# A change to a kernel

A Trainium2 kernel in raw Bass. Each change is traced through the code before it is run; then its result is given, and at the end why.

## The inputs

From the reference program:

~~~python
kernel_name = 'mk_flamingo_gated_d1_seqx_r4_0bcec6'
~~~

The reference program's inputs, by name, type and shape:

~~~text
x: float32 [2, 512, 1024]
ctx_4096: float32 [2, 1024, 1024]
g_xattn: float32 [1]
g_ffn: float32 [1]
L0_xattn_x1_scale: float32 [1]
L0_xattn_x1_zp: float32 [1]
L0_xattn_x2_scale: float32 [1]
L0_xattn_x2_zp: float32 [1]
L0_ffn_W_base: float32 [1024, 1024]
L0_ffn_b_base: float32 [1024]
L0_ffn_W_gate: float32 [8, 1024]
L0_ffn_W_thr: float32 [1024]
L0_ffn_b_thr: float32 [1]
L0_ffn_A_w: float32 [8, 16, 1024]
L0_ffn_B_w: float32 [8, 1024, 16]
~~~

## The kernel

This version passes the check below. Parts that the changes do not touch are left out, as marked.

~~~python
from contextlib import ExitStack
import concourse.bass as bass
from concourse import mybir
# ... lines 4 to 9 stand in the diff
P = 128
ROUND = 12582912.0
QMAX = 255.0
CENTRE = 128.0
EPS = 1e-5
SCALING = 2.0
MAX_THRESHOLD = 0.125
def gated_block(nc, x, ctx_in, g_x, g_f, x1_scale, x1_zp, x2_scale, x2_zp,
                W_base, b_base, W_gate, W_thr, b_thr, A_w, B_w, out):
    B, S, D = x.shape
    O = W_base.shape[0]
    E, R, _ = A_w.shape
    assert E * R == P and O == D
    KT = D // P
    MT = S // P
    T = B * MT
    H = 512
    NH = D // H
    KH = KT // NH
    CPH = KT // 2
    CPB = NH * CPH
# ... lines 31 to 36 stand in the diff
    WH = O // P // NH
    chunks = [("ctx", c) for c in range(CPB)] + [("A", 0), ("gates", 0)]
    chunks += [("W", o) for o in range(O // P)] + [("B", 0)]
# ... lines 40 to 54 stand in the diff
            flips += [("q1", MT), ("q1", MT + 1)]
    flip_no = {key: n for n, key in enumerate(flips)}
# ... lines 57 to 65 stand in the diff
        before_in_bank[key] = last_in_bank.get(i)
        last_in_bank[i] = key
    copies = [k for k in flips if k[0] == "q1"]
    reads = [k for k in flips if k[0] != "q1"]
    split_keys = [k for k in reads if k[0] not in ("rows", "cols")]
    copy_no = {key: n for n, key in enumerate(copies)}
    read_no = {key: n for n, key in enumerate(reads)}
    split_no = {key: n for n, key in enumerate(split_keys)}
    works = [("q", t) for t in range(MT)] + [("n", 0), ("n", 1), ("q", MT), ("q", MT + 1), ("n", 2)]
    works += [("q", MT + 2), ("q", MT + 3)] + [("n", t) for t in range(3, T)]
    work_no = {key: n for n, key in enumerate(works)}
    es = ExitStack()
    with es:
        def sb(name, shape, dt=F32):
            return es.enter_context(nc.sbuf_tensor(name, shape, dt))
        def sem(name):
            return es.enter_context(nc.semaphore(name))
        xs = sb("xs", [P, T, D])
        q2 = sb("q2", [P, KT, D], BF16)
        ring = sb("ring", [P, NS, 2 * H])
        work = sb("work", [P, NW, D])
        q1 = sb("q1", [P, 2, D], BF16)
        q1T = sb("q1T", [P, KT, S], BF16)
        WTh = sb("WTh", [P, KT, WC], F32R)
        WTl = sb("WTl", [P, KT, WC], F32R)
        BTh = sb("BTh", [P, O], F32R)
        BTl = sb("BTl", [P, O], F32R)
        lnTh = sb("lnTh", [P, 2, D], F32R)
        lnTl = sb("lnTl", [P, 2, D], F32R)
        hw = sb("hw", [P, P])
        hwTh = sb("hwTh", [P, P], F32R)
        hwTl = sb("hwTl", [P, P], F32R)
        colbc = sb("colbc", [P, D])
# ... lines 99 to 105 stand in the diff
        st = sb("st", [P, 2, T, 2, 6])
        mv = sb("mv", [P, 2, T, 2])
        cf = sb("cf", [P, 2, T, 5])
        rt = sb("rt", [P, T])
        gt = sb("gt", [P, 2, 64])
        bank = [es.enter_context(nc.psum_tensor(f"bank{i}", [P, H], F32)) for i in range(8)]
        S1, Z1, S2, Z2, GX, GF, BT_ = [prm[:, i:i + 1] for i in range(7)]
        (R1, R2, TGX, TGF, SS, CA, D1, D1C, RROW, BROW, NBT, Z1D, D2) = [con[:, i:i + 1] for i in range(13)]
        s_scales = sem("s_scales")
        s_param = sem("s_param")
        s_recip = sem("s_recip")
        s_bias = sem("s_bias")
        x_loaded = [sem(f"x_loaded{t}") for t in range(T)]
        slot_loaded = [sem(f"slot_loaded{s}") for s in range(NS)]
        s_ident = sem("s_ident")
        pool_step = sem("pool_step")
        dve_step = sem("dve_step")
        act_step = sem("act_step")
        s_tanh = sem("s_tanh")
        s_const = sem("s_const")
        moments = [sem("ln1_moments"), sem("ln2_moments")]
        coefs = [sem("ln1_coefs"), sem("ln2_coefs")]
        q1_affine = sem("q1_affine")
        q1_ready = sem("q1_ready")
        ctx_affine = sem("ctx_affine")
# ... lines 131 to 136 stand in the diff
        x1_part = sem("x1_part")
        x1_ready = sem("x1_ready")
        row_added = sem("row_added")
        ln_ready = sem("ln_ready")
        g_ready = sem("g_ready")
        max_ready = sem("max_ready")
# ... lines 143 to 154 stand in the diff
        def source(key):
            kind, n = key
            dst = ring[:, slot_of[key], :]
            if kind == "ctx":
                b, h, k2 = n // CPB, n % CPB // CPH, n % CPH
                src = ctx_in[b, 2 * k2 * P:2 * (k2 + 1) * P, h * H:(h + 1) * H].rearrange("(k p) n -> p k n", p=P)
                return dst.rearrange("p (k n) -> p k n", k=2), src
            if kind == "A":
                return dst, A_w.rearrange("e r d -> (e r) d")
            if kind == "W":
                return dst, W_base[n * P:(n + 1) * P, :]
            if kind == "B":
# ... lines 167 to 169 left out
        def _(sp):
            def load_x(t):
                b, m = t // MT, t % MT
                sp.dma_start(xs[:, t, :], x[b, m * P:(m + 1) * P, :]).then_inc(x_loaded[t], 16)
            def load(n):
                key = chunks[n]
                if n >= NS:
                    old = chunks[n - NS]
                    if old[0] == "ctx":
                        sp.wait_ge(q2_ready, old[1] + 1)
                    elif old[0] == "B":
                        sp.wait_ge(b_regrouped, 1)
                    else:
                        last = (old[0], old[1], 0 if old[0] == "gates" else 1)
                        sp.wait_ge(flipped, flip_no[last] + 1)
                s = slot_of[key]
                if key[0] == "gates":
                    sp.dma_start(ring[0:E, s, :], W_gate).then_inc(slot_loaded[s], 16)
                    sp.dma_start(ring[E:E + 1, s, :], W_thr.rearrange("(a d) -> a d", a=1)).then_inc(gates_loaded, 16)
                else:
                    dst, src = source(key)
                    sp.dma_start(dst, src).then_inc(slot_loaded[s], 16)
            for t in range(MT):
                load_x(t)
            n_first = len(chunks) - CPB
            for n in range(n_first):
                if n == CPB:
                    sp.dma_start(tb[:, :], b_base.rearrange("(a d) -> a d", a=1).to_broadcast([P, O])).then_inc(s_bias, 16)
                load(n)
            for t in range(MT, T):
                load_x(t)
            for n in range(n_first, len(chunks)):
                load(n)
# ... lines 203 to 221 stand in the diff
                return src[:, :], lnTh[:, j, cols], lnTl[:, j, cols]
            if kind == "B":
                v = [t_[:, :].rearrange("k (p j) -> k j p", j=8)[:, 4 * i:4 * i + 4, :] for t_ in (BTh, BTl)]
                return src[:, :].rearrange("k (j p) -> k j p", j=4), v[0], v[1]
            if kind == "gates":
                s = src[:, 0:KT * 16].rearrange("p (k c) -> p k c", k=KT)[:, :, 0:E + 1]
                return s, WTh[:, :, P:G], WTl[:, :, P:G]
            c0 = 0 if kind == "A" else GP + n * P
            s = src[:, :].rearrange("p (k c) -> p k c", k=KH)
            return s, WTh[:, i * KH:(i + 1) * KH, c0:c0 + P], WTl[:, i * KH:(i + 1) * KH, c0:c0 + P]
        def prod_bank(h, m):
            return ((3, 4, 5, 0), (3, 4, 1, 2))[h][m]
        @block.gpsimd
        def _(pool):
            n_step = [0]
            def link(ins):
# ... lines 238 to 248 stand in the diff
                nc.gpsimd.memset(WTl[:, :, G:GP].bitcast(F32), 0.0).then_inc(s_ident, 1)
            def ln_coefs(i, t):
                pool.wait_ge(moments[i], t + 1)
                mean, var = mv[:, i, t, 0:1], mv[:, i, t, 1:2]
                ve, y, c, scale, bias = [cf[:, i, t, n:n + 1] for n in range(5)]
                link(nc.gpsimd.tensor_scalar(ve, var, EPS, None, ALU.add))
                link(nc.gpsimd.tensor_tensor(scale if i else y, ve, mhalf[:, :], ALU.pow))
                if i == 0:
                    link(nc.gpsimd.tensor_tensor(scale, y, R1, ALU.mult))
                    link(nc.gpsimd.tensor_tensor(c, mean, scale, ALU.mult))
                    nc.gpsimd.tensor_tensor(bias, Z1, c, ALU.subtract).then_inc(coefs[i], 1)
# ... lines 260 to 265 stand in the diff
                pool.wait_ge(x1_part, (b * NH + h) * MT + m + 1)
                part = xs[:, b * MT + m, h * H:(h + 1) * H]
                nc.gpsimd.tensor_tensor(part, part, colbc[:, h * H:(h + 1) * H], ALU.add).then_inc(x1_ready, 1)
            def after_product(b):
                for m in range(MT):
                    add_columns(b, 0, m)
                for m in range(MT):
                    add_columns(b, 1, m)
                    if m:
                        ln_coefs(1, b * MT + m - 1)
                ln_coefs(1, b * MT + MT - 1)
            def add_bias(t):
                pool.wait_ge(row_added, t + 1)
                nc.gpsimd.tensor_tensor(xs[:, t, :], xs[:, t, :], tb[:, :], ALU.add).then_inc(xb_ready, 1)
            pool.wait_ge(s_scales, 4 * 16)
# ... lines 281 to 286 stand in the diff
                if t == 0:
# ... lines 288 to 300 stand in the diff
                    kind, t = works[n - NW]
                    if kind == "q":
                        act.wait_ge(q1_ready, t + 1)
                    else:
                        act.wait_ge(flipped, flip_no["ln", t, 1] + 1)
                return work[:, n % NW, :]
            def affine_q1(t):
                w = work_free(("q", t))
                act.wait_ge(coefs[0], t + 1)
                nc.scalar.activation(w, xs[:, t, :], ACT.Identity, bias=cf[:, 0, t, 4:5],
# ... lines 311 to 315 left out
            def add_row_term(t):
                if t % MT == 0:
                    act.wait_ge(flip_read, read_no["rows", t // MT] + 1)
                act.wait_ge(ln_ready, t + 1)
                nc.scalar.activation(xs[:, t, :], xs[:, t, :], ACT.Identity, bias=rt[:, t:t + 1],
                                     scale=1.0).then_inc(row_added, 1)
            def copy_q1T(t):
                m = t % MT
                act.wait_ge(flipped, flip_no["q1", t] + 1)
                if t >= MT and m == 0:
                    act.wait_ge(prod_ready, NH * MT)
                nc.scalar.copy(q1T[:, :, m * P:(m + 1) * P],
                               bank[flip_bank_of["q1", t]][:, :].bitcast(BF16).rearrange("p (k c) -> p k c", k=KT)
                               ).then_inc(q1T_copied, 1)
# ... lines 330 to 336 stand in the diff
                w = work_free(("n", t))
                act.wait_ge(coefs[1], t + 1)
                nc.scalar.activation(w, xs[:, t, :], ACT.Identity, bias=cf[:, 1, t, 4:5],
                                     scale=cf[:, 1, t, 3:4]).then_inc(ln_ready, 1)
            def gate_exps(t):
                j = t % 2
                g = bank[3 * j]
                act.wait_ge(g_ready, t + 1)
                act.wait_ge(max_ready, t + 1)
# ... lines 346 to 357 stand in the diff
            for c in range(CPH):
                affine_ctx(c)
                copy_q1T(c)
            for c in range(CPH, CPB):
                affine_ctx(c)
# ... lines 363 to 372 stand in the diff
            for t in range(T):
# ... lines 374 to 384 stand in the diff
                    nc.scalar.copy(colbc[:, :].rearrange("p (j e r) -> p e j r", j=8, e=E),
                                   ring[:, slot_of["B", 0], :].rearrange("p (e j r) -> p e j r", e=E, j=8)
# ... lines 387 to 397 stand in the diff
                    split_hi(("ln", t + 1, 0))
                    split_hi(("ln", t + 1, 1))
                if t + 3 == A1_AFTER:
                    affine_q1(MT)
                    affine_q1(MT + 1)
                if t + 2 == A1_AFTER:
                    for c in range(CPB, CPB + 2):
                        affine_ctx(c)
                    copy_q1T(MT)
# ... lines 407 to 409 left out
                    for c in range(CPB + 2, CPB + 5):
                        affine_ctx(c)
                if t + 1 == A1_AFTER:
                    for c in range(CPB + 5, 2 * CPB):
                        affine_ctx(c)
        @block.vector
        def _(dve):
            n_step = [0]
            def link(ins):
                n_step[0] += 1
                ins.then_inc(dve_step, 1)
                dve.wait_ge(dve_step, n_step[0])
            def ln_moments(i, t):
                if i == 0:
                    dve.wait_ge(x_loaded[t], 16)
                for h in range(NH):
                    if i == 1:
                        b, m = t // MT, t % MT
                        dve.wait_ge(x1_ready, (b * NH + h) * MT + m + 1)
                    ins = nc.vector.bn_stats(st[:, i, t, h, :], xs[:, t, h * H:(h + 1) * H])
                    ins.then_inc(dve_step, 1)
                    n_step[0] += 1
                dve.wait_ge(dve_step, n_step[0])
                nc.vector.bn_aggr(mv[:, i, t, :], st[:, i, t, :, :].rearrange("p a b -> p (a b)")).then_inc(moments[i], 1)
            def round_q1(t):
                dve.wait_ge(q1_affine, t + 1)
                w = work[:, work_no["q", t] % NW, :]
                link(nc.vector.tensor_scalar(w, w, QMAX, 0.0, ALU.min, ALU.max))
                if t >= 2:
                    dve.wait_ge(flipped, flip_no["q1", t - 2] + 1)
                nc.vector.tensor_scalar(q1[:, t % 2, :], w, ROUND, ROUND + CENTRE,
                                        ALU.add, ALU.subtract).then_inc(q1_ready, 1)
            def round_ctx(c):
                b, h, k2 = c // CPB, c % CPB // CPH, c % CPH
                dve.wait_ge(ctx_affine, c + 1)
# ... lines 445 to 451 stand in the diff
                                        ROUND, ROUND + CENTRE, ALU.add, ALU.subtract).then_inc(q2_ready, 1)
            def row_term(b):
                dve.wait_ge(flipped, flip_no["rows", b] + 1)
                nc.vector.tensor_scalar(rt[:, b * MT:(b + 1) * MT], bank[flip_bank_of["rows", b]][:, 0:MT], RROW, BROW,
                                        ALU.mult, ALU.add).then_inc(flip_read, 1)
            def col_term(b, h):
                dve.wait_ge(flipped, flip_no["cols", b, h] + 1)
                if b:
# ... lines 460 to 467 stand in the diff
                    nc.vector.scalar_tensor_tensor(out=part, in0=bank[prod_bank(h, m)][:, :], scalar=CA, in1=part,
                                                   op0=ALU.mult, op1=ALU.add).then_inc(x1_part, 1)
            def split_lo(key):
                dve.wait_ge(flip_hi, split_no[key] + 1)
                src, hi, lo = split_views(key)
                nc.vector.tensor_tensor(lo, src, hi.bitcast(F32), ALU.subtract).then_inc(flip_read, 1)
            def gate_max(t):
                j = t % 2
                dve.wait_ge(g_ready, t + 1)
                link(nc.vector.tensor_reduce(gt[:, j, 0:1], bank[3 * j][:, P:P + E], AX.X, ALU.max))
                nc.vector.tensor_scalar(gt[:, j, 1:2], gt[:, j, 0:1], -1.0, None, ALU.mult).then_inc(max_ready, 1)
            def gate_weights(t):
# ... lines 480 to 482 left out
                link(nc.vector.tensor_scalar(g[:, 3:4], g[:, 2:3], 1.0, None, ALU.add))
                link(nc.vector.reciprocal(g[:, 5:7], g[:, 3:5]))
                link(nc.vector.tensor_scalar(g[:, 7:8], g[:, 5:6], MAX_THRESHOLD, None, ALU.mult))
                link(nc.vector.tensor_scalar(g[:, 16:16 + E], g[:, 8:8 + E], g[:, 6:7], g[:, 7:8],
                                             ALU.mult, ALU.subtract))
                link(nc.vector.tensor_scalar(g[:, 24:24 + E], g[:, 16:16 + E], 0.0, 0.0, ALU.max, ALU.add,
                                             accum_out=g[:, 32:33]))
                link(nc.vector.tensor_scalar(g[:, 33:34], g[:, 32:33], 0.0, g[:, 32:33], ALU.is_equal, ALU.add))
                link(nc.vector.reciprocal(g[:, 34:35], g[:, 33:34]))
# ... lines 492 to 515 stand in the diff
            nc.vector.reciprocal(R2, S2).then_inc(s_recip, 1)
            for t in range(1, MT):
                ln_moments(0, t)
            round_q1(0)
            round_q1(1)
            round_ctx(0)
            round_q1(2)
            round_q1(3)
            round_ctx(1)
            round_ctx(2)
            link(nc.vector.tensor_scalar(D1, Z1, -1.0, CENTRE, ALU.mult, ALU.add))
            link(nc.vector.tensor_scalar(D2, Z2, -1.0, CENTRE, ALU.mult, ALU.add))
            link(nc.vector.tensor_tensor(SS, S1, S2, ALU.mult))
# ... lines 529 to 531 left out
            round_ctx(6)
            round_ctx(7)
            dve.wait_ge(s_param, 3 * 16)
            dve.wait_ge(s_tanh, 2)
            link(nc.vector.tensor_tensor(CA, SS, TGX, ALU.mult))
            link(nc.vector.tensor_tensor(D1C, CA, D1, ALU.mult))
            link(nc.vector.tensor_tensor(RROW, CA, D2, ALU.mult))
            link(nc.vector.tensor_tensor(Z1D, RROW, D1, ALU.mult))
# ... lines 540 to 574 stand in the diff
                if t + 3 == A1_AFTER:
                    for m in range(MT, T):
                        ln_moments(0, m)
                if t + 2 == A1_AFTER:
                    round_q1(MT)
                    round_q1(MT + 1)
                    for c in range(CPB, CPB + 2):
                        round_ctx(c)
                    round_q1(MT + 2)
                    round_q1(MT + 3)
                    round_ctx(CPB + 2)
                if t + 1 == A1_AFTER:
                    for c in range(CPB + 3, CPB + 8):
                        round_ctx(c)
# ... lines 589 to 596 stand in the diff
        @block.tensor
        def _(pe):
            mm = nc.tensor.matmul
            def flip_bank(key):
                old = before_in_bank[key]
                if old and old in copy_no:
                    pe.wait_ge(q1T_copied, copy_no[old] + 1)
                elif old:
                    pe.wait_ge(flip_read, read_no[old] + 1)
                return bank[flip_bank_of[key]]
            def flip_q1(t):
                pe.wait_ge(q1_ready, t + 1)
                pb = flip_bank(("q1", t))[:, :].bitcast(BF16)
                for k in range(KT):
                    ins = nc.tensor.transpose(pb[:, k * P:(k + 1) * P], q1[:, t % 2, k * P:(k + 1) * P], idb[:, :])
                ins.then_inc(flipped, 1)
            def row_sums(b):
                pe.wait_ge(q1T_copied, (b + 1) * MT)
                pb = flip_bank(("rows", b))
                for m in range(MT):
                    for k in range(KT):
# ... lines 618 to 631 stand in the diff
                        ins = mm(bank[prod_bank(h, m)][:, :], q1T[:, k, m * P:(m + 1) * P],
# ... lines 633 to 638 stand in the diff
                if i == 0:
                    arrived(pe, (kind, n))
                for k in range(KH):
                    ins = nc.tensor.transpose(pb[:, k * P:(k + 1) * P], s[:, (i * KH + k) * P:(i * KH + k + 1) * P],
                                              idf[:, :])
                ins.then_inc(flipped, 1)
            def flip_gates():
                arrived(pe, ("gates", 0))
                pe.wait_ge(gates_loaded, 16)
                pb = flip_bank(("gates", 0, 0))
                for k in range(KT):
                    ins = nc.tensor.transpose(pb[:, k * 16:k * 16 + E + 1],
                                              ring[0:E + 1, slot_of["gates", 0], k * P:(k + 1) * P],
                                              idf[0:E + 1, 0:E + 1])
                ins.then_inc(flipped, 1)
            def flip_B(i):
                pb = flip_bank(("B", 0, i))
                pe.wait_ge(b_regrouped, 1)
                for j in range(4):
                    ins = nc.tensor.transpose(pb[:, j * P:(j + 1) * P], colbc[:, (4 * i + j) * P:(4 * i + j + 1) * P],
                                              idf[:, :])
                ins.then_inc(flipped, 1)
            def flip_ln(t):
                pe.wait_ge(ln_ready, t + 1)
                s = work[:, work_no["n", t] % NW, :]
                for i in range(NH):
                    pb = flip_bank(("ln", t, i))
                    for k in range(KH):
# ... lines 667 to 748 stand in the diff
                moe(t)
_INS = ['x', 'ctx_4096', 'g_xattn', 'g_ffn', 'L0_xattn_x1_scale', 'L0_xattn_x1_zp', 'L0_xattn_x2_scale',
        'L0_xattn_x2_zp', 'L0_ffn_W_base', 'L0_ffn_b_base', 'L0_ffn_W_gate', 'L0_ffn_W_thr', 'L0_ffn_b_thr',
        'L0_ffn_A_w', 'L0_ffn_B_w']
def kernel(**inputs):
    import numpy as _np
    import concourse.bacc as _bacc
    from concourse import mybir as _mybir
# ... lines 757 to 759 left out
    for name in _INS:
        a = _np.ascontiguousarray(inputs[name])
        arrays[f"in_{name}_dram"] = a
        args.append(nc.dram_tensor(f"in_{name}_dram", a.shape, _mybir.dt.from_np(a.dtype), kind="ExternalInput").ap())
    shape = inputs['x'].shape
    args.append(nc.dram_tensor("out_0_dram", shape, _mybir.dt.float32, kind="ExternalOutput").ap())
# ... lines 766 to 768 left out
~~~

## The check

Each version is built for the chip and then run in the instruction-level simulator with its race detector on. The run must end, and the outputs must be finite and agree with the reference within bounds. A version can fail by a data race, a semaphore race, a deadlock, NaN or inf, wrong values, a read of memory that it has not written, or a refusal by the build. The simulator fills memory that was never written with NaN and refuses most reads of bytes that still belong to an earlier tile.

## Change 1, to the kernel above

~~~diff
--- before.py
+++ after.py
@@ -4,6 +4,7 @@
 F32 = mybir.dt.float32
 F32R = mybir.dt.float32r
 BF16 = mybir.dt.bfloat16
+FP16 = mybir.dt.float16
 ALU = mybir.AluOpType
 ACT = mybir.ActivationFunctionType
 AX = mybir.AxisListType
@@ -31,6 +32,10 @@
     G = P + E + 1
     GP = G + G % 2
     WC = GP + O
+    NP = 3
+    step = -(-WC // (2 * NP)) * 2
+    piece = [(i * step, min((i + 1) * step, WC)) for i in range(NP)]
+    outp = [(max(GP - a, 0), max(a - GP, 0), b - max(a, GP)) for a, b in piece]
     NS = 6
     NW = 3
     A1_AFTER = 3
@@ -40,15 +45,16 @@
     chunks += [("ctx", c) for c in range(CPB, B * CPB)]
     slot_of = {key: n % NS for n, key in enumerate(chunks)}
     turn_of = {key: n // NS + 1 for n, key in enumerate(chunks)}
-    flips = [("q1", t) for t in range(MT)] + [("rows", 0), ("cols", 0, 0), ("cols", 0, 1)]
+    flips = [("q1", t) for t in range(MT)] + [("rows", 0), ("cols", 0, 0)]
     early = [("A", 0, 0), ("A", 0, 1), ("gates", 0, 0)] + [("W", o, i) for o in range(WH) for i in range(NH)]
     late = [("W", o, i) for o in range(WH, O // P) for i in range(NH)] + [("B", 0, 0), ("B", 0, 1)]
-    flips += early + [("ln", 0, 0), ("ln", 0, 1)] + late
+    flips += early + [("cols", 0, 1)] + late[:6] + [("ln", 0, 0), ("ln", 0, 1)] + late[6:]
     for t in range(T):
         if t == A1_AFTER:
             flips += [("rows", 1), ("cols", 1, 0), ("cols", 1, 1)]
         if t + 1 == A1_AFTER:
             flips += [("q1", MT + 2), ("q1", MT + 3)]
+        flips += [("hw", t, 0)]
         if t + 1 < T:
             flips += [("ln", t + 1, 0), ("ln", t + 1, 1)]
         if t + 2 == A1_AFTER:
@@ -57,9 +63,9 @@
     flip_bank_of, before_in_bank, last_in_bank = {}, {}, {}
     for n, key in enumerate(flips):
         if key in early:
-            i = (6, 7, 3, 4, 5, 0, 1, 2)[early.index(key) % 8]
+            i = (7, 5, 0)[early.index(key) % 3]
         elif key in late:
-            i = (3, 4, 5, 6, 7)[late.index(key) % 5]
+            i = (5, 6, 7, 0, 5, 6, 7, 5, 6, 7)[late.index(key)]
         else:
             i = 6 + sum(k not in early and k not in late for k in flips[:n]) % 2
         flip_bank_of[key] = i
@@ -99,7 +105,9 @@
         tb = sb("tb", [P, O])
         idf = sb("idf", [P, P])
         idb = sb("idb", [P, P], BF16)
-        ones_b = sb("ones_b", [P, P], BF16)
+        ones_b = sb("ones_b", [P, 2], BF16)
+        ones_h = sb("ones_h", [P, P], FP16)
+        colacc = sb("colacc", [P, H], FP16)
         mhalf = sb("mhalf", [P, 1])
         prm = sb("prm", [P, 8])
         con = sb("con", [P, 16])
@@ -131,6 +139,7 @@
         q2_ready = sem("q2_ready")
         flipped = sem("flipped")
         flip_hi = sem("flip_hi")
+        col_added = sem("col_added")
         flip_read = sem("flip_read")
         q1T_copied = sem("q1T_copied")
         prod_ready = sem("prod_ready")
@@ -143,12 +152,9 @@
         exp_ready = sem("exp_ready")
         hw_ready = sem("hw_ready")
         b_regrouped = sem("b_regrouped")
-        hw_flipped = sem("hw_flipped")
-        hw_hi = sem("hw_hi")
-        hw_lo = sem("hw_lo")
-        base_half = sem("base_half")
+        base_part = sem("base_part")
         xb_ready = sem("xb_ready")
-        out_half = sem("out_half")
+        out_part = sem("out_part")
         gates_loaded = sem("gates_loaded")
         s_stored = sem("s_stored")
         block = es.enter_context(nc.Block())
@@ -203,19 +209,20 @@
             for t in range(T):
                 b, m = t // MT, t % MT
                 if t < T - 1:
-                    sp.wait_ge(out_half, NH * (t + 1))
+                    sp.wait_ge(out_part, NP * (t + 1))
                     sp.dma_start(out[b, m * P:(m + 1) * P, :], xs[:, t, :]).then_inc(s_stored, 16)
                 else:
-                    for h in range(NH):
-                        sp.wait_ge(out_half, NH * t + h + 1)
-                        sp.dma_start(out[b, m * P:(m + 1) * P, h * H:(h + 1) * H],
-                                     xs[:, t, h * H:(h + 1) * H]).then_inc(s_stored, 16)
-            sp.wait_ge(s_stored, 16 * (T - 1 + NH))
+                    for i, (_, c, n) in enumerate(outp):
+                        sp.wait_ge(out_part, NP * t + i + 1)
+                        sp.dma_start(out[b, m * P:(m + 1) * P, c:c + n], xs[:, t, c:c + n]).then_inc(s_stored, 16)
+            sp.wait_ge(s_stored, 16 * (T - 1 + NP))
         def arrived(eng, key):
             eng.wait_ge(slot_loaded[slot_of[key]], 16 * turn_of[key])
         def split_views(key):
             kind, n, i = key
             src = bank[flip_bank_of[key]]
+            if kind == "hw":
+                return src[:, 0:P], hwTh[:, :], hwTl[:, :]
             if kind == "ln":
                 j = n % 2
                 cols = slice(i * H, (i + 1) * H)
@@ -238,11 +245,15 @@
                 n_step[0] += 1
                 ins.then_inc(pool_step, 1)
                 pool.wait_ge(pool_step, n_step[0])
+            for i, p in enumerate((x1_scale, x1_zp, x2_scale, x2_zp)):
+                pool.dma_start(prm[:, i:i + 1], p.rearrange("(a d) -> a d", a=1).to_broadcast([P, 1])
+                               ).then_inc(s_scales, 16)
             link(nc.gpsimd.memset(idf[:, :], 0.0))
             link(nc.gpsimd.affine_select(out=idf[:, :], in_=idf[:, :], compare_op=ALU.not_equal, fill=1.0,
                                          base=0, pattern=[[-1, P]], channel_multiplier=1))
             nc.gpsimd.tensor_copy(idb[:, :], idf[:, :]).then_inc(s_ident, 1)
             nc.gpsimd.memset(ones_b[:, :], 1.0).then_inc(s_ident, 1)
+            nc.gpsimd.memset(ones_h[:, :], 1.0).then_inc(s_ident, 1)
             link(nc.gpsimd.memset(mhalf[:, :], -0.5))
             if GP > G:
                 nc.gpsimd.memset(WTh[:, :, G:GP].bitcast(F32), 0.0).then_inc(s_ident, 1)
@@ -260,6 +271,21 @@
                 else:
                     link(nc.gpsimd.tensor_tensor(c, mean, scale, ALU.mult))
                     nc.gpsimd.tensor_scalar(bias, c, -1.0, None, ALU.mult).then_inc(coefs[i], 1)
+            n_add = [0]
+            def sum_k(c):
+                b, h, k2 = c // CPB, c % CPB // CPH, c % CPH
+                pool.wait_ge(q2_ready, c + 1)
+                tiles = [q2[:, 2 * k2 + i, h * H:(h + 1) * H] for i in range(2)]
+                if k2 == 0:
+                    if c:
+                        pool.wait_ge(flipped, flip_no["cols", (c - 1) // CPB, (c - 1) % CPB // CPH] + 1)
+                    nc.gpsimd.tensor_tensor(colacc[:, :], tiles[0], tiles[1], ALU.add).then_inc(col_added, 1)
+                    n_add[0] += 1
+                else:
+                    for tile in tiles:
+                        pool.wait_ge(col_added, n_add[0])
+                        nc.gpsimd.tensor_tensor(colacc[:, :], colacc[:, :], tile, ALU.add).then_inc(col_added, 1)
+                        n_add[0] += 1
             def add_columns(b, h, m):
                 if m == 0:
                     pool.wait_ge(flip_read, read_no["cols", b, h] + 1)
@@ -281,6 +307,8 @@
             pool.wait_ge(s_recip, 1)
             for m in range(MT):
                 ln_coefs(0, m)
+            for c in range(CPB):
+                sum_k(c)
             after_product(0)
             pool.wait_ge(s_const, 2)
             for t in range(T):
@@ -288,13 +316,15 @@
                     for m in range(MT, T):
                         ln_coefs(0, m)
                 if t == A1_AFTER:
+                    for c in range(CPB, 2 * CPB):
+                        sum_k(c)
                     after_product(1)
                 add_bias(t)
         @block.scalar
         def _(act):
-            for i, p in enumerate((x1_scale, x1_zp, x2_scale, x2_zp, g_x, g_f, b_thr)):
-                act.dma_start(prm[:, i:i + 1], p.rearrange("(a d) -> a d", a=1).to_broadcast([P, 1])
-                              ).then_inc(s_scales if i < 4 else s_param, 16)
+            for i, p in enumerate((g_x, g_f, b_thr)):
+                act.dma_start(prm[:, 4 + i:5 + i], p.rearrange("(a d) -> a d", a=1).to_broadcast([P, 1])
+                              ).then_inc(s_param, 16)
             def work_free(key):
                 n = work_no[key]
                 if n >= NW:
@@ -330,7 +360,9 @@
             def split_hi(key):
                 act.wait_ge(flipped, flip_no[key] + 1)
                 if key[0] == "ln" and key[1] >= 2:
-                    act.wait_ge(base_half, NH * (key[1] - 1))
+                    act.wait_ge(base_part, NP * (key[1] - 1))
+                if key[0] == "hw" and key[1]:
+                    act.wait_ge(base_part, NP * key[1])
                 src, hi, _ = split_views(key)
                 nc.scalar.copy(hi, src).then_inc(flip_hi, 1)
             def normalise(t):
@@ -346,12 +378,6 @@
                 nc.scalar.activation(gt[:, j, 2:3], g[:, G - 1:G], ACT.Exp, bias=NBT, scale=-1.0).then_inc(exp_ready, 1)
                 nc.scalar.activation(gt[:, j, 8:8 + E], g[:, P:P + E], ACT.Exp, bias=gt[:, j, 1:2],
                                      accum_out=gt[:, j, 4:5]).then_inc(exp_ready, 1)
-            def hw_split_hi(t):
-                j = t % 2
-                act.wait_ge(hw_flipped, t + 1)
-                if t:
-                    act.wait_ge(base_half, NH * t)
-                nc.scalar.copy(hwTh[:, :], bank[3 * j][:, 256:256 + P]).then_inc(hw_hi, 1)
             for t in range(MT):
                 affine_q1(t)
             act.wait_ge(s_recip, 2)
@@ -363,10 +389,11 @@
             act.wait_ge(s_param, 3 * 16)
             nc.scalar.activation(TGX, GX, ACT.Tanh).then_inc(s_tanh, 1)
             nc.scalar.activation(TGF, GF, ACT.Tanh).then_inc(s_tanh, 1)
-            for key in early:
+            for key in early + late[:4]:
                 split_hi(key)
-                if key == ("W", 0, 1):
-                    normalise(0)
+            normalise(0)
+            split_hi(late[4])
+            split_hi(late[5])
             act.wait_ge(s_const, 2)
             split_hi(("ln", 0, 0))
             split_hi(("ln", 0, 1))
@@ -374,11 +401,7 @@
                 if t + 1 < T and t + 1 != MT:
                     normalise(t + 1)
                 if t == 0:
-                    for key in late[:2]:
-                        split_hi(key)
-                gate_exps(t)
-                if t == 0:
-                    for key in late[2:8]:
+                    for key in late[6:8]:
                         split_hi(key)
                     arrived(act, ("B", 0))
                     act.wait_ge(x1_ready, NH * MT)
@@ -387,11 +410,12 @@
                                    ).then_inc(b_regrouped, 1)
                     split_hi(late[8])
                     split_hi(late[9])
+                gate_exps(t)
                 add_row_term(t)
                 if t + 1 == A1_AFTER:
                     copy_q1T(MT + 2)
                     copy_q1T(MT + 3)
-                hw_split_hi(t)
+                split_hi(("hw", t, 0))
                 if t + 1 == MT:
                     normalise(t + 1)
                 if t + 1 < T:
@@ -445,7 +469,7 @@
                 s = ring[:, slot_of["ctx", c], :]
                 link(nc.vector.tensor_scalar(s, s, QMAX, 0.0, ALU.min, ALU.max))
                 if b:
-                    dve.wait_ge(flipped, flip_no["cols", 0, h] + 1)
+                    dve.wait_ge(col_added, (h + 1) * (KT - 1))
                     dve.wait_ge(prod_ready, (h + 1) * MT)
                 nc.vector.tensor_scalar(q2[:, 2 * k2:2 * k2 + 2, h * H:(h + 1) * H],
                                         s.rearrange("p (k n) -> p k n", k=2),
@@ -460,8 +484,10 @@
                     dve.wait_ge(x1_ready, (h + 1) * MT)
                 nc.vector.tensor_scalar(colbc[:, h * H:(h + 1) * H], bank[flip_bank_of["cols", b, h]][:, :], D1C, None,
                                         ALU.mult).then_inc(flip_read, 1)
-            def add_product(b, h):
+            def add_product(b, h, col_term):
                 for m in range(MT):
+                    if m == 2:
+                        col_term(b, h)
                     n = (b * NH + h) * MT + m
                     dve.wait_ge(prod_ready, n + 1)
                     part = xs[:, b * MT + m, h * H:(h + 1) * H]
@@ -492,24 +518,19 @@
                 link(nc.vector.tensor_scalar(g[:, 40:40 + E], g[:, 24:24 + E], g[:, 34:35], SCALING,
                                              ALU.mult, ALU.mult))
                 if t:
-                    dve.wait_ge(hw_flipped, t)
+                    dve.wait_ge(flipped, flip_no["hw", t - 1, 0] + 1)
                 nc.vector.tensor_tensor(hw[:, :].rearrange("p (e r) -> p e r", e=E),
                                         bank[3 * j][:, 0:P].rearrange("p (e r) -> p e r", e=E),
                                         g[:, 40:40 + E].unsqueeze(2).to_broadcast([P, E, R]),
                                         ALU.mult).then_inc(hw_ready, 1)
-            def hw_split_lo(t):
-                j = t % 2
-                dve.wait_ge(hw_hi, t + 1)
-                nc.vector.tensor_tensor(hwTl[:, :], bank[3 * j][:, 256:256 + P], hwTh[:, :].bitcast(F32),
-                                        ALU.subtract).then_inc(hw_lo, 1)
             def finish(t):
                 j = t % 2
                 dve.wait_ge(xb_ready, t + 1)
-                for h in range(NH):
-                    dve.wait_ge(base_half, NH * t + h + 1)
-                    part = xs[:, t, h * H:(h + 1) * H]
-                    nc.vector.scalar_tensor_tensor(out=part, in0=bank[3 * j + 1 + h][:, :], scalar=TGF, in1=part,
-                                                   op0=ALU.mult, op1=ALU.add).then_inc(out_half, 1)
+                for i, (a, c, n) in enumerate(outp):
+                    dve.wait_ge(base_part, NP * t + i + 1)
+                    part = xs[:, t, c:c + n]
+                    nc.vector.scalar_tensor_tensor(out=part, in0=bank[3 * j + i][:, a:a + n], scalar=TGF, in1=part,
+                                                   op0=ALU.mult, op1=ALU.add).then_inc(out_part, 1)
             ln_moments(0, 0)
             dve.wait_ge(s_scales, 4 * 16)
             nc.vector.reciprocal(R1, S1).then_inc(s_recip, 1)
@@ -540,35 +561,32 @@
             link(nc.vector.tensor_scalar(BROW, Z1D, float(D), None, ALU.mult))
             link(nc.vector.tensor_scalar(NBT, BT_, -1.0, None, ALU.mult))
             row_term(0)
-            col_term(0, 0)
-            add_product(0, 0)
-            col_term(0, 1)
-            add_product(0, 1)
+            add_product(0, 0, col_term)
+            for key in early:
+                split_lo(key)
+            add_product(0, 1, col_term)
+            split_lo(late[0])
+            split_lo(late[1])
             ln_moments(1, 0)
+            split_lo(late[2])
+            split_lo(late[3])
             dve.wait_ge(s_bias, 16)
             nc.vector.tensor_scalar(tb[:, :], tb[:, :], TGF, None, ALU.mult).then_inc(s_const, 2)
-            for key in early:
-                split_lo(key)
-                if key == ("W", 0, 1):
-                    ln_moments(1, 1)
+            split_lo(late[4])
+            split_lo(late[5])
+            ln_moments(1, 1)
             split_lo(("ln", 0, 0))
             split_lo(("ln", 0, 1))
+            for key in late[6:]:
+                split_lo(key)
+            ln_moments(1, 2)
+            ln_moments(1, 3)
             for t in range(T):
                 if t and t != A1_AFTER:
                     finish(t - 1)
-                if t == 0:
-                    for key in late[:2]:
-                        split_lo(key)
                 gate_max(t)
-                if t == 0:
-                    split_lo(late[2])
                 gate_weights(t)
-                if t == 0:
-                    for key in late[3:]:
-                        split_lo(key)
-                    ln_moments(1, 2)
-                    ln_moments(1, 3)
-                hw_split_lo(t)
+                split_lo(("hw", t, 0))
                 if t + 1 < T:
                     split_lo(("ln", t + 1, 0))
                     split_lo(("ln", t + 1, 1))
@@ -589,8 +607,7 @@
                     finish(t)
                     row_term(1)
                     for h in range(NH):
-                        col_term(1, h)
-                        add_product(1, h)
+                        add_product(1, h, col_term)
                     for m in range(MT, T):
                         ln_moments(1, m)
             finish(T - 1)
@@ -618,14 +635,15 @@
                         ins = mm(pb[:, m:m + 1], q1T[:, k, m * P:(m + 1) * P], ones_b[:, 0:1],
                                  start=(k == 0), stop=(k == KT - 1))
                 ins.then_inc(flipped, 1)
-            def product(b, h):
-                sums = flip_bank(("cols", b, h))
+            def product(b, h, weights=()):
+                weights = list(weights)
                 for k in range(KT):
                     if k % 2 == 0:
                         pe.wait_ge(q2_ready, (b * NH + h) * CPH + k // 2 + 1)
-                    ins = mm(sums[:, :], ones_b[:, :], q2[:, k, h * H:(h + 1) * H], start=(k == 0), stop=(k == KT - 1))
-                    if k == KT - 1:
-                        ins.then_inc(flipped, 1)
+                    if weights and k >= 2:
+                        for _ in range(2):
+                            if weights:
+                                flip_weight(weights.pop(0))
                     for m in ((2, 3, 0, 1) if h and k == 0 else range(MT)):
                         if k == 0 and h == 1 and m < 2:
                             pe.wait_ge(x1_part, b * NH * MT + m + 1)
@@ -633,6 +651,16 @@
                                  q2[:, k, h * H:(h + 1) * H], start=(k == 0), stop=(k == KT - 1))
                         if k == KT - 1:
                             ins.then_inc(prod_ready, 1)
+            def column_sums(b, h):
+                pe.wait_ge(col_added, (b * NH + h + 1) * (KT - 1))
+                mm(flip_bank(("cols", b, h))[:, :], ones_h[:, :], colacc[:, :], start=True, stop=True).then_inc(flipped, 1)
+            def flip_weight(key):
+                if key[0] == "gates":
+                    flip_gates()
+                elif key[0] == "B":
+                    flip_B(key[2])
+                else:
+                    flip_weights(*key)
             def flip_weights(kind, n, i):
                 pb = flip_bank((kind, n, i))
                 s = ring[:, slot_of[kind, n], :]
@@ -667,82 +695,73 @@
                         ins = nc.tensor.transpose(pb[:, k * P:(k + 1) * P],
                                                   s[:, (i * KH + k) * P:(i * KH + k + 1) * P], idf[:, :])
                     ins.then_inc(flipped, 1)
-            def gates(t):
+            def combined(t, i):
                 j = t % 2
-                pe.wait_ge(flip_read, read_no["ln", t, 1] + 1)
+                a, b = piece[i]
+                o = bank[3 * j + i][:, 0:b - a]
                 for k in range(KT):
                     hi, lo = lnTh[:, j, k * P:(k + 1) * P], lnTl[:, j, k * P:(k + 1) * P]
-                    o = bank[3 * j][:, 0:GP]
-                    mm(o, hi, WTh[:, k, 0:GP], start=(k == 0), stop=False)
-                    mm(o, hi, WTl[:, k, 0:GP], start=False, stop=False)
-                    ins = mm(o, lo, WTh[:, k, 0:GP], start=False, stop=(k == KT - 1))
-                ins.then_inc(g_ready, 1)
-            def base(t, h, k):
-                j = t % 2
-                hi, lo = lnTh[:, j, k * P:(k + 1) * P], lnTl[:, j, k * P:(k + 1) * P]
-                o, cols = bank[3 * j + 1 + h][:, :], slice(GP + h * H, GP + (h + 1) * H)
-                mm(o, hi, WTh[:, k, cols], start=(k == 0), stop=False)
-                mm(o, hi, WTl[:, k, cols], start=False, stop=False)
-                mm(o, lo, WTh[:, k, cols], start=False, stop=False)
+                    mm(o, hi, WTh[:, k, a:b], start=(k == 0), stop=False, skip_group_check=True)
+                    mm(o, hi, WTl[:, k, a:b], start=False, stop=False, skip_group_check=True)
+                    ins = mm(o, lo, WTh[:, k, a:b], start=False, stop=(k == KT - 1), skip_group_check=True)
+                if i == 0:
+                    ins.then_inc(g_ready, 1)
             def flip_hw(t):
-                j = t % 2
                 pe.wait_ge(hw_ready, t + 1)
-                nc.tensor.transpose(bank[3 * j][:, 256:256 + P], hw[:, :], idf[:, :]).then_inc(hw_flipped, 1)
+                pb = flip_bank(("hw", t, 0))
+                nc.tensor.transpose(pb[:, 0:P], hw[:, :], idf[:, :]).then_inc(flipped, 1)
             def moe(t):
                 j = t % 2
-                pe.wait_ge(hw_lo, t + 1)
+                pe.wait_ge(flip_read, read_no["hw", t, 0] + 1)
                 hi, lo = hwTh[:, :], hwTl[:, :]
-                for h in range(NH):
-                    o, cols = bank[3 * j + 1 + h][:, :], slice(h * H, (h + 1) * H)
-                    mm(o, hi, BTh[:, cols], start=False, stop=False)
-                    mm(o, hi, BTl[:, cols], start=False, stop=False)
-                    mm(o, lo, BTh[:, cols], start=False, stop=True).then_inc(base_half, 1)
-            pe.wait_ge(s_ident, 2 + 2 * (GP > G))
+                for i, (a, c, n) in enumerate(outp):
+                    o = bank[3 * j + i][:, a:a + n]
+                    mm(o, hi, BTh[:, c:c + n], start=False, stop=False, skip_group_check=True)
+                    mm(o, hi, BTl[:, c:c + n], start=False, stop=False, skip_group_check=True)
+                    mm(o, lo, BTh[:, c:c + n], start=False, stop=True, skip_group_check=True).then_inc(base_part, 1)
+            pe.wait_ge(s_ident, 3 + 2 * (GP > G))
             for t in range(MT):
                 flip_q1(t)
             row_sums(0)
-            for h in range(NH):
-                product(0, h)
-            pe.wait_ge(x1_part, NH * MT)
-            flip_weights("A", 0, 0)
-            flip_weights("A", 0, 1)
-            flip_gates()
-            for o in range(WH):
-                for i in range(NH):
-                    flip_weights("W", o, i)
+            product(0, 0)
+            column_sums(0, 0)
+            pe.wait_ge(x1_part, 2)
+            product(0, 1, early)
+            column_sums(0, 1)
+            for key in late[:6]:
+                flip_weight(key)
             flip_ln(0)
-            pe.wait_ge(flip_read, read_no[early[-1]] + 1)
+            for key in late[6:]:
+                flip_weight(key)
+            pe.wait_ge(flip_read, read_no[late[3]] + 1)
             for t in range(T):
                 if t == A1_AFTER:
                     row_sums(1)
-                    pe.wait_ge(hw_lo, t)
-                    pe.wait_ge(out_half, NH * (t - 1))
+                    pe.wait_ge(out_part, NP * (t - 1))
+                    pe.wait_ge(out_part, NP * (t - 1) + 1)
                     product(1, 0)
-                    pe.wait_ge(out_half, NH * t)
+                    column_sums(1, 0)
+                    pe.wait_ge(out_part, NP * t)
                     product(1, 1)
+                    column_sums(1, 1)
                     pe.wait_ge(x1_part, 2 * NH * MT)
                 if t >= 2:
-                    pe.wait_ge(out_half, NH * (t - 1))
+                    pe.wait_ge(out_part, NP * (t - 1))
                 if t == 1:
                     pe.wait_ge(flip_read, read_no[late[-1]] + 1)
-                gates(t)
-                for k in range(KT):
-                    base(t, 0, k)
-                    if t == 0:
-                        flip_weights(*late[k])
+                pe.wait_ge(flip_read, read_no["ln", t, 1] + 1)
+                combined(t, 0)
                 if t == 0:
-                    flip_B(0)
-                    flip_B(1)
+                    pe.wait_ge(flip_read, read_no[late[-1]] + 1)
+                    pe.wait_ge(x1_part, NH * MT)
+                combined(t, 1)
                 if t + 1 == A1_AFTER:
                     flip_q1(MT + 2)
                     flip_q1(MT + 3)
                 flip_hw(t)
                 if t + 1 < T:
                     flip_ln(t + 1)
-                if t == 0:
-                    pe.wait_ge(flip_read, read_no[late[-1]] + 1)
-                for k in range(KT):
-                    base(t, 1, k)
+                combined(t, 2)
                 if t + 2 == A1_AFTER:
                     flip_q1(MT)
                     flip_q1(MT + 1)
~~~

### Trace

1. Hunks in order.
 - FP16 alias added.
 - `NP`, `piece`, `outp`: W columns split in three.
 - `flips` reordered; ("hw", t, 0) added.
 - Banks of `early` become (7, 5, 0) cycled; `late` gets a list of ten.
 - `ones_b` shrinks to [P, 2]; `ones_h` and `colacc` (fp16) are new.
 - Semaphores: `col_added`, `base_part`, `out_part` come; `hw_*`, `base_half`, `out_half` go.
 - SP stores follow `out_part`.
 - Pool: four scale DMAs, `ones_h` memset, `sum_k`.
 - ACT: three parameter DMAs, `split_hi` for hw, new order of splits.
 - DVE: `col_term` moves inside `add_product`; new order of splits; three-part `finish`.
 - PE: `product` interleaves weight flips, `column_sums`, `combined`, three-part `moe`, changed waits.

2. Sizes. H = 512 and NH = 2 give D = 1024, KT = 8, CPH = 4, CPB = 8. The scheme with A1_AFTER = 3 and prod_bank's four entries gives MT = 4; two batches give T = 8. With E = 8 (16 columns per k hold E+1, R = 16), G = 137, GP = 138, WC = 1162, step = 388. `piece` is (0,388), (388,776), (776,1162). `outp` is (138,0,250), (0,250,388), (0,638,386), and 250+388+386 = 1024. Each piece fits one 512-word bank, and the offsets are even.

3. Does `moe` accumulate correctly into bank 3j at columns 138:388? `combined(t, 0)` starts with `start=(k == 0)` over 0:388, which sets those bits, and `moe` adds with start False. The gate columns 0:138 share the bank, but `moe` waits for the hw `flip_read`, which follows `hw_ready` and so the DVE reads. Closed.

4. Is fp16 exact enough for `colacc`? q2 holds integers in [-128, 127]; eight of them stay within 1024, exact in fp16. The `ones_h` matmul sums in fp32. `col_added` rises 1+2+2+2 = 7 = KT-1 per half, which matches `(b * NH + h + 1) * (KT - 1)`. Reuse of `colacc` waits on the cols flip. Closed.

5. Does `flipped` count in PE order? The list is q1 0..3, rows0, cols00, eleven early, cols01, late 0..5, ln00, ln01, late 6..9. PE does `product(0, 0)`, `column_sums(0, 0)`, `product(0, 1, early)`, where k = 2..7 pops two each, twelve slots for eleven keys. Then `column_sums(0, 1)`, `late[:6]`, `flip_ln(0)`, `late[6:]`. At t = 2, q1 6 and 7 precede hw2 in both. The order agrees.

6. Does `flip_read` count in DVE order? `row_term(0)`, col00, early, col01, late 0..5, ln, late 6..9: it equals `reads`. ACT's order early, late 0..5, ln, late 6..9 equals `split_keys`. Closed.

7. Deadlock at the start? The B flips need `b_regrouped`, which needs x1_ready 8. Pool reaches the eighth only after `ln_coefs(1, 1)`, which needs moments 2; DVE issues `ln_moments(1, 1)` before `late[6:]`. ACT's `normalise(0)` needs moments 1, issued after late 0 and 1, which ACT has already split. No cycle is found.

8. Banks of the interleaved flips. `prod_bank` gives h = 0 the banks 3, 4, 5, 0 for m = 0..3 and h = 1 the banks 3, 4, 1, 2. Early flips: A00 to 7, A01 to 5, gates to 0, W00 to 7, W01 to 5, and so on. Open sums of `product(0, 1)` are in 3, 4, 1, 2, so early flips do not hit them. But banks 5 and 0 hold the finished sums of `product(0, 0)`, m = 2 and m = 3. Who ensures these are read before A01 and gates overwrite them?

9. `flip_bank` looks only at `before_in_bank`. Earlier flips used 6 and 7 only, so A01 is the first key of bank 5 and gates the first of bank 0. For both, `old` is None and `flip_bank` waits on nothing.

10. The removed `pe.wait_ge(x1_part, NH * MT)` used to stand before the weight flips. Its replacement is `pe.wait_ge(x1_part, 2)`. Inside `product(0, 1)` the waits are `pe.wait_ge(x1_part, b * NH * MT + m + 1)` only for m < 2, values 1 and 2. Those cover the reads of banks 3 and 4. The read of bank 5 is announced by x1_part 3 and that of bank 0 by x1_part 4.

11. Can another wait cover it? At k = 2 PE first flips A00 into bank 7, whose predecessor is cols00, so PE waits for flip_read 2. DVE runs `if m == 2: col_term(b, h)` and then the add for m = 2. Flip_read 2 therefore arrives after m = 0 and 1 but before the DVE read of bank 5. It does not order A01.

12. The q2 wait at k = 2 asks `q2_ready` 6. DVE runs all of `round_ctx(0)` to `round_ctx(7)` before `row_term(0)`, so it orders nothing either. `arrived` for A is slot 8 % 6 = 2, freed by ctx 2's `q2_ready`; gates take slot 3 after ctx 3. SP does not wait on x1_part for them. `idf` is ready from the start.

13. Result: PE writes bank 5 by the A01 transposes, and DVE reads `bank[prod_bank(0, 2)][:, :]` in `scalar_tensor_tensor`, with no edge from the read to the write. The same holds for gates on bank 0 and m = 3. The engines run in parallel, joined only by semaphores. The Trainium skill's PSUM page states that a TensorE write against a VectorE access in one bank and quadrant at once is a collision with wrong data. Here a late DVE would also lose the product outright.

14. Is it saved by timing? After x1_part 2, PE runs eight 512-column matmuls and then A00, while DVE runs one copy and one add. They may finish in the favourable order for bank 5, but nothing states it, and a race detector judges the missing order. The second use of bank 5, W01, does wait on `flip_read` of A01, which DVE posts after all of `add_product(0, 0)`; only the first uses are bare.

15. Remaining places. `combined(0, 0)` uses bank 0 after `flip_read` of late[3], W51, the last key there. `combined(0, 1)` waits x1_part 8 for banks 1 and 2. `product(1, 0)` at t = 3 waits out_part 6 for banks 3, 4, 5 and 7 for bank 0; `product(1, 1)` waits 9. `s_ident` reaches 5 = 3 + 2. These close.

16. Weighing: counts, spaces and values hold. The one fault is the first flips into banks 5 and 0, issued in `product(0, 1, early)` with x1_part known only to be 2. It is met early, on every build, as an unordered pair. The forecast is a data race in PSUM.

Verdict before the run: it fails with a data race (chance of passing: 9 in 100).

### Result

The version failed with a data race.

~~~text
PsumBankConflict: PSUM bank conflict (core 0): PE WRITE(bank5) and the earlier DVE READ(bank5) both use PSUM bank 5, partitions 0-31, and nothing orders them: the earlier instruction is DVE instruction #52 and engine PE is only synchronized with DVE instructions through #51.
Prior Instruction I-790 : DVE TensorScalarPtr wait:S[prod_ready]>=3 out=[dt.float32@xs_set+2048:[[8192, 128], [1, 512]]] in=[dt.float32@bank5_set:[[512, 128], [1, 512]], dt.float32@con_set+5:[[16, 128], [1, 1]], dt.float32@xs_set+2048:[[8192, 128], [1, 512]]] op0=AluOpType.mult reverse0=False op1=AluOpType.add reverse1=False apply_transpose=False is_tensor_scalar_addr=False is_scalar_tensor_tensor=True is_tensor_tensor_scan=False negate_second_output=False  update:S[x1_part]++1
Current Instruction I-1427 :  PE Matmult out=[dt.float32@bank5_set:[[512, 128], [1, 128]]] in=[dt.float32@idf_set:[[128, 128], [1, 128]], dt.float32@ring_set+2560:[[6144, 128], [1, 128]]] start_tensor_calc=True stop_tensor_calc=True is_transpose=True tile_size=(128, 128) tile_position=(0, 0) 
~~~

## Trying a fix

Steps 8 to 13 found this. Bank 5 is `prod_bank(0, 2)`, DVE instruction #52 is the add that waits `prod_ready` 3, and the PE write is the first A01 transpose. PE knows DVE only through #51. The repair can supply `x1_part` 3 for bank 5 and 4 for bank 0, before the first interleaved flip.

~~~diff
--- before.py
+++ after.py
@@ -642,4 +642,5 @@
                         pe.wait_ge(q2_ready, (b * NH + h) * CPH + k // 2 + 1)
                     if weights and k >= 2:
+                        pe.wait_ge(x1_part, (b * NH + h) * MT)
                         for _ in range(2):
                             if weights:
~~~

The interleaved flips now wait for `x1_part` 4, which DVE posts after reading banks 5 and 0. Later users of those banks follow through `flip_read`. No cycle arises: the four adds need `prod_ready` 1 to 4 and the cols00 flip, all issued before `product(0, 1, early)`. DVE posts all increments in order, so later ones do not race with the wait. The remaining risk is a second fault in the reordered splits or left-out lines. Chance of passing: 88 in 100.

The patched version passed the check.

The run confirms that `x1_part` 4 closes bank 5; bank 0 was in no message, and no run tested it alone. The patched version was not run on a chip. The patch cures the fault and keeps the interleaving. It orders somewhat more than the fault needs: A00 in bank 7 and the products from k = 2 now also wait for all four adds, though A01 needs only 3. No further place shows in the printed code.

## Why change 1 failed

The deciding rule, from the code and the message, is that a write into a bank needs an edge from the last read of that bank by another engine, whether a flip or a product filled it. Before the change, `pe.wait_ge(x1_part, NH * MT)` held every weight flip. On a chip, the Trainium skill's PSUM page says that overlapping access by two engines in one bank and quadrant raises an error and can corrupt reads.

The trace in hindsight. The forecast was right, by the right cause. Steps 9 to 11 decided it, and they hold. One detail of step 1 is false: it says that the `hw_*` semaphores go, but only `hw_flipped`, `hw_hi` and `hw_lo` go, while `hw_ready` stays and `flip_hw` waits on it. The forecast does not rest on that detail. Gates on bank 0 against the m = 3 read is not in the message; the patched version closes it too, since `x1_part` 4 covers both. Step 3 mentions only the DVE reads of the gate columns; the ACT reads by `gate_exps` likely join through lines left out.

To carry over. When work is moved earlier and a broad wait is narrowed, list every PSUM bank the moved writes touch and, for each first use, find the wait covering the last read of that bank's previous contents, including contents that the bank-tracking table does not record.
